# A change to a kernel

A Trainium2 kernel in raw Bass. Each change is traced through the code before it is run; then its result is given, and at the end why.

## The inputs

From the reference program:

~~~python
kernel_name = 'mk_gnn_resnorm_d1_gnn_r32_53ad30'
_drawn_inputs = setup_inputs
def setup_inputs(seed: int=0):
    np.random.seed(seed)
    _w = jnp.asarray
    def _rec_inputs():
        import jax
        import jax.numpy as jnp
        _gk = jax.random.key(seed)
        x = -0.0005121 + 1.001 * jax.random.normal(jax.random.fold_in(_gk, 1), (3125, 64), jnp.float32)
        _s = jax.random.randint(jax.random.fold_in(_gk, 2), (25000,), 0, 3125, jnp.int32)
        _d = jax.random.randint(jax.random.fold_in(_gk, 3), (25000,), 0, 3125, jnp.int32)
        _loop = jnp.arange(3125, dtype=jnp.int32)
        src = jnp.concatenate([_s, _d, _loop])
        dst = jnp.concatenate([_d, _s, _loop])
        _o = jnp.argsort(dst, stable=True)
        src = src[_o]
        dst = dst[_o]
        edge_weight1 = 0.000614103 + 0.999867 * jax.random.normal(jax.random.fold_in(_gk, 12), (53125, 1), jnp.float32)
        return (x, src, dst, edge_weight1)
    x, src, dst, edge_weight1 = _rec_inputs()
    def _L0_gnn_setup():
        import jax, jax.numpy as jnp
        import numpy as np
        N_NODES = 50000
        N_EDGES = 25000
        IN_C, HID_C, OUT_C = (64, 128, 64)
        def _mp_layer(x, src, dst, edge_attr, W, b):
            n = x.shape[0]
            loops = jnp.arange(n, dtype=src.dtype)
            src2 = jnp.concatenate([src, loops])
            dst2 = jnp.concatenate([dst, loops])
            ea2 = jnp.concatenate([edge_attr, jnp.zeros((n, edge_attr.shape[1]), dtype=edge_attr.dtype)], axis=0)
            x_i = x[dst2]
            x_j = x[src2]
            msg = jnp.concatenate([x_i, x_j, ea2], axis=1) @ W + b
            agg = jax.ops.segment_sum(msg, dst2, num_segments=n)
            return jax.nn.relu(agg)
        key = jax.random.key(seed)
        k = jax.random.split(key, 8)
        x = jax.random.normal(k[0], (N_NODES, IN_C), dtype=jnp.float32)
        edge_index = jax.random.randint(k[1], (2, N_EDGES), 0, N_NODES, dtype=jnp.int64)
        edge_attr = jax.random.normal(k[2], (N_EDGES, 1), dtype=jnp.float32)
        s1 = 1.0 / np.sqrt(2 * IN_C + 1)
        s2 = 1.0 / np.sqrt(2 * HID_C + 1)
        W1 = jax.random.uniform(k[3], (2 * IN_C + 1, HID_C), jnp.float32, -s1, s1)
        b1 = jax.random.uniform(k[4], (HID_C,), jnp.float32, -s1, s1)
        W2 = jax.random.uniform(k[5], (2 * HID_C + 1, OUT_C), jnp.float32, -s2, s2)
        b2 = jax.random.uniform(k[6], (OUT_C,), jnp.float32, -s2, s2)
        return {'x': x, 'edge_index': edge_index, 'edge_attr': edge_attr, 'W1': W1, 'b1': b1, 'W2': W2, 'b2': b2}
    _L0_gnn_all = _L0_gnn_setup()
    _L0_gnn_in = {k: v for k, v in _L0_gnn_all.items() if k in ('W1', 'b1', 'W2', 'b2')}
    del _L0_gnn_all
    return {'x': x, 'src': src, 'dst': dst, 'edge_weight1': edge_weight1, 'L0_gnn_W1': _L0_gnn_in['W1'], 'L0_gnn_b1': _L0_gnn_in['b1'], 'L0_gnn_W2': _L0_gnn_in['W2'], 'L0_gnn_b2': _L0_gnn_in['b2']}
def setup_inputs(seed=0):
    import zlib
    import numpy as np
    out = dict(_drawn_inputs(seed))
    spreads = {}
    factors = {}
    for name, (base, spread) in spreads.items():
        noise = np.random.default_rng([zlib.crc32(name.encode()), seed]).standard_normal(out[name].shape)
        drawn = base * np.exp(spread * noise) if base else spread * noise
        out[name] = jnp.asarray(drawn.astype(out[name].dtype))
    for name, factor in factors.items():
        out[name] = (out[name] * factor).astype(out[name].dtype)
    return out
~~~

## The kernel

This version passes the check below. Parts that the changes do not touch are left out, as marked.

~~~python
import concourse.bass as bass
from concourse import mybir
from contextlib import ExitStack
FP32 = mybir.dt.float32
BF16 = mybir.dt.bfloat16
I32 = mybir.dt.int32
FP16 = mybir.dt.float16
ALU = mybir.AluOpType
ACT = mybir.ActivationFunctionType
AX = mybir.AxisListType
N = 3125
C = 64
HID = 128
Q = 125
G = N // Q
EPS = 1e-5
SLOTS = 128
WD = 5
K = N // WD
J = K // Q
PW = 3 * C
XC = C + 1
XW = 3 * XC
SETS = ((0, 8, 0), (9, 8, 10), (17, 8, 18))
SINGLE = 8
KW = 26
XA = 12
KB = 12
ROUND = 12582912.0
MID = N // 2
BATCHES = ((0, 6), (6, 12), (12, 16), (16, 19), (19, 22), (22, 25))
def gnn(nc, x, x_tiles, dst, edges, edge_attr, W1, b1, W2, b2, out, E):
    EC = E // Q
    BG = max(b - a for a, b in BATCHES)
    with ExitStack() as ctx:
        def sb(name, shape, dt):
            return ctx.enter_context(nc.sbuf_tensor(name, shape, dt))
        def pb(name, shape, dt):
            return ctx.enter_context(nc.psum_tensor(name, shape, dt))
        def sem(name):
            return ctx.enter_context(nc.semaphore(name))
        se_dram = nc.dram_tensor("se_scratch", [N], FP32, kind="Internal").ap()
# ... lines 43 to 46 left out
        ident = sb("ident", [128, 128], FP32)
        ident16 = sb("ident16", [128, Q], BF16)
        iota2 = sb("iota2", [128, SLOTS, 2], BF16)
        thr = sb("thr", [Q, J], FP32)
# ... lines 51 to 56 left out
        adj = sb("adj", [128, G * G * Q + 1], BF16)
        adj4 = adj[:, 0:G * G * Q].rearrange("p (g h e) -> p g h e", g=G, h=G)
        free = [G * G * Q]
        def tail(shape, dt):
            n = 1
            for s in shape[1:]:
                n *= s
            n *= 2 if dt in (FP32, I32) else 1
            free[0] -= n + n % 2
            ap = adj[0:shape[0], free[0] - free[0] % 2:free[0] - free[0] % 2 + n]
            free[0] -= free[0] % 2
            if dt is not BF16:
                ap = ap.bitcast(dt)
            if len(shape) == 3:
                ap = ap.rearrange("p (a b) -> p a b", a=shape[1])
            return ap
        se_w = tail([Q, J, WD], FP32)
        se_junk = tail([Q, J * WD, SLOTS], BF16)
        attrs = tail([Q, J, SLOTS], FP32)
        d_f = tail([Q, J, SLOTS], FP32)
        sums_group = free[0] // (G * Q)
        x_rest = tail([Q, G, C], FP32)
        dst_rows = tail([Q, EC + 2], I32)
        rows16 = tail([Q, EC + 1], FP16)
        edge_of = tail([Q, J, 2], FP32)
        block_of = tail([Q, J], FP32)
        iota5 = tail([Q, Q], FP32)
        thr_mid = tail([Q, J], FP32)
        past = tail([Q, J, Q], FP32)
        pick = tail([Q, J, Q], FP16)
        ones = tail([Q, EC], BF16)
        brows = tail([KB, HID + C], FP32)
        brest = tail([KB, 2, HID + C], FP32)
        bpart = tail([KB, 3, HID + C], BF16)
        junk = tail([Q, J, EC], BF16)
        cnt2 = tail([Q, J], FP32)
        off_idx = tail([Q, J], I32)
        pairs = tail([Q, J, 2 * SLOTS], I32)
        hi_q = tail([Q, J, SLOTS], FP32)
        lo_f = tail([Q, J, SLOTS], FP32)
        hi_f = tail([Q, J, SLOTS], FP32)
        w_f = tail([Q, J, SLOTS], FP32)
        p_f = tail([Q, J, SLOTS], FP32)
        m_f = tail([Q, J, SLOTS], FP32)
        key_f = tail([Q, J, SLOTS], FP32)
        assert free[0] // (G * Q) > 5 and sums_group > 5 * (J - 1) + 2
        keyl = sb("keyl", [128, G, KW], BF16)
        keyr = sb("keyr", [128, G, KW], BF16)
        ohl = [sb(f"ohl{s}", [128, 5 if s == 0 else 4, Q, 2], BF16) for s in range(3)]
        ohr = [sb(f"ohr{s}", [128, 5 if s == 0 else 4, G * WD, 2], BF16) for s in range(3)]
        x3_flat = sb("x3", [Q, G * XW + 1], BF16)
        x3 = x3_flat[:, 0:G * XW].rearrange("p (g c) -> p g c", g=G)
        z3 = sb("z3", [Q, G, PW], BF16)
        s_sum = sb("s_sum", [Q, XC], FP32)
# ... lines 111 to 119 left out
        def late(shape):
            n = 2
            for d in shape[1:]:
                n *= d
            ap = x3_flat[:, used[0]:used[0] + n].bitcast(FP32)
            used[0] += n
            if len(shape) == 3:
                ap = ap.rearrange("p (a b) -> p a b", a=shape[1])
            return ap
# ... lines 129 to 143 left out
        pset = [pb(f"pset{s}", [128, 2, 512], FP32) for s in range(3)]
        acc = pb("acc", [128, 512], FP32)
        dense = pb("dense", [128, 512], FP32)
        def bank2(g):
            return pset[(g // 2) % 3][:, g % 2, 0:PW]
        MW = C + 2
        BANK_GROUPS = 512 // MW
        NBANK = -(-G // BANK_GROUPS)
        gz_dram = nc.dram_tensor("gz_scratch", [N, C], FP32, kind="Internal").ap()
# ... lines 153 to 155 left out
        free[0] = G * G * Q
# ... lines 157 to 189 left out
        pairs_in = [sem(f"pairs_in{j}") for j in range(J)]
# ... lines 191 to 193 left out
        o_out = [sem("o_out0"), sem("o_out1")]
        consts = sem("consts")
        pick_consts = sem("pick_consts")
        rowsf_ready = sem("rowsf_ready")
        pick_ready = sem("pick_ready")
        rows_done = sem("rows_done")
        pickch = sem("pick_chain")
        off_ready = sem("off_ready")
        key_ready = sem("key_ready")
        keyt_done = sem("keyt_done")
        keys_ready = sem("keys_ready")
        xs_rest = sem("xs_rest")
        xs_ready = sem("xs_ready")
# ... lines 207 to 214 left out
        evac = [sem(f"evac{s}") for s in range(4)]
# ... lines 216 to 224 left out
        zs_ready = sem("zs_ready")
# ... lines 226 to 235 left out
        def _(gp):
# ... lines 237 to 244 left out
            gp.iota(thr_mid, [[Q * WD, J]], base=-MID, channel_multiplier=WD,
                    allow_small_or_imprecise_dtypes=True).then_inc(pick_consts, 1)
            gp.memset(ones[:, :], 1.0).then_inc(pick_consts, 1)
            gp.memset(ident[:, :], 0.0).then_inc(consts, 1)
            gp.wait_ge(consts, 1)
            gp.affine_select(out=ident[:, :], in_=ident[:, :], compare_op=ALU.not_equal, fill=1.0,
                             base=0, pattern=[[-1, 128]], channel_multiplier=1).then_inc(consts, 1)
            gp.wait_ge(consts, 2)
            gp.tensor_copy(ident16[:, :], ident[:, 0:Q]).then_inc(consts, 1)
            gp.memset(ones_f[:, :], 1.0)
            gp.iota(iota2[:, :, :], [[1, SLOTS], [0, 2]], base=0, channel_multiplier=0,
                    allow_small_or_imprecise_dtypes=True).then_inc(consts, 1)
            gp.memset(keyl[:, :, SINGLE + 1:SINGLE + 2], 0.0).then_inc(consts, 1)
            gp.memset(keyr[:, :, SINGLE + 1:SINGLE + 2], 0.0).then_inc(consts, 1)
            gp.memset(x3[:, :, C:XC], 1.0).then_inc(consts, 1)
            gp.memset(x3[:, :, XC + C:2 * XC], 0.0).then_inc(consts, 1)
            gp.memset(x3[:, :, 2 * XC + C:3 * XC], 0.0).then_inc(consts, 1)
            def gather_edges(j):
                gp.wait_ge(off_ready, j + 1)
                gp.indirect_dma_start(pairs[:, j, :], None, edges,
                                      bass.IndirectOffsetOnAxis(off_idx[:, j:j + 1], 0)).then_inc(pairs_in[j], 16)
            def gather_attrs(j):
                gp.indirect_dma_start(attrs[:, j, :], None, edge_attr,
                                      bass.IndirectOffsetOnAxis(off_idx[:, j:j + 1], 0)).then_inc(attrs_in[j], 16)
            gather_edges(0)
            gather_attrs(0)
# ... lines 271 to 276 left out
            def split_sums(j):
# ... lines 278 to 283 left out
                gp.wait_ge(sech, 4 * j + 1)
                gp.tensor_tensor(r[:, :, 0], v, s0[:, :, 0], ALU.subtract).then_inc(sech, 1)
                gp.wait_ge(sech, 4 * j + 2)
                gp.tensor_copy(s1, r[:, :, 0:1].broadcast_to(wide)).then_inc(sech, 1)
                gp.wait_ge(sech, 4 * j + 3)
                gp.tensor_tensor(r[:, :, 1], r[:, :, 0], s1[:, :, 0], ALU.subtract).then_inc(sech, 1)
                gp.wait_ge(sech, 4 * j + 4)
                gp.tensor_copy(s2, r[:, :, 1:2].broadcast_to(wide)).then_inc(se_parts, 1)
# ... lines 292 to 294 left out
            def blink(ins):
                done[0] += 1
                ins.then_inc(bchain, 1)
                gp.wait_ge(bchain, done[0])
# ... lines 299 to 307 left out
            for h in range(G + 1):
# ... lines 309 to 331 left out
                gp.wait_ge(pch, n + 5)
                gp.tensor_tensor(z3[:, d, 2 * C:3 * C], zr[:, :], z3[:, d, C:2 * C], ALU.subtract).then_inc(z3_ready, 1)
                gp.wait_ge(pch, n + 4)
                gp.tensor_tensor(base[:, d, :], t2[:, :], zs[:, 2 * C:3 * C], ALU.add).then_inc(base_ready, 1)
# ... lines 336 to 340 left out
            with gp.If(missed):
                gp.memset(g_free[:, 0:1], 0.0).then_inc(g_sems["base_ready"], 1)
                gp.memset(g_free[:, 1:2], 0.0).then_inc(g_sems["z_stored"], 16)
                gp.memset(g_zero[:, :], 0.0).then_inc(g_sems["consts"], 1)
                gp.memset(g_msg[:, C + 1:C + 2], 1.0).then_inc(g_sems["consts"], 1)
                gp.iota(g_iota[:, :], [[1, N]], base=0, channel_multiplier=0,
                        allow_small_or_imprecise_dtypes=True).then_inc(g_sems["consts"], 1)
                gp.wait_ge(g_sems["loaded"], 16 * 6)
                for layer, table in ((0, x), (1, gz_dram)):
                    if layer:
                        gp.wait_ge(g_sems["z_stored"], 16 * (G + 1))
                    with gp.Fori(0, EC) as c:
                        gp.wait_ge(g_sems[f"chunk_done{layer}"], c + 1)
                        gp.tensor_copy(g_idx[:, :], g_edges[:, bass.ds(c, 1), 0]).then_inc(g_sems["idx_ready"], 1)
                        gp.wait_ge(g_sems["idx_ready"], c + 1 + layer * EC)
                        gp.tensor_copy(g_msg[:, C:C + 1], g_attr[:, bass.ds(c, 1)]).then_inc(g_sems[f"attr_ready{layer}"], 1)
                        gp.indirect_dma_start(g_msg[:, 0:C], None, table,
# ... lines 358 to 364 left out
        def _(dve):
            chain = [0]
            def link(ins):
                chain[0] += 1
                ins.then_inc(dch, 1)
                dve.wait_ge(dch, chain[0])
            dve.wait_ge(dst_in, 16)
            dve.tensor_scalar(rows16[:, 0:EC], dst_rows[:, 2:EC + 2], -float(MID), None, ALU.add).then_inc(rowsf_ready, 1)
            dve.wait_ge(pick_consts, 2)
            dve.tensor_tensor(edge_of, dst_rows[:, 0:2].unsqueeze(1).broadcast_to([Q, J, 2]),
                              block_of.unsqueeze(2).broadcast_to([Q, J, 2]), ALU.subtract).then_inc(pickch, 1)
            dve.wait_ge(pickch, 1)
            def pick_row(j):
                dve.tensor_scalar(past[:, j, :], iota5, edge_of[:, j, 1:2], None, ALU.is_gt).then_inc(pickch, 1)
                dve.wait_ge(pickch, j + 2)
                dve.scalar_tensor_tensor(out=pick[:, j, :], in0=iota5, scalar=edge_of[:, j, 0:1],
                                         in1=past[:, j, :], op0=ALU.is_gt, op1=ALU.subtract).then_inc(pick_ready, 1)
            def row_bank(j):
                return pset[j // 2][0:Q, j % 2, :]
            def offset(j):
                dve.wait_ge(rows_done, j + 1)
                link(dve.scalar_tensor_tensor(out=junk[:, j, :], in0=row_bank(j)[:, 0:EC], scalar=thr_mid[:, j:j + 1],
                                              in1=ones[:, :], op0=ALU.is_lt, op1=ALU.mult,
                                              accum_out=cnt2[:, j:j + 1]))
                dve.scalar_tensor_tensor(out=off_idx[:, j:j + 1], in0=row_bank(j)[:, EC:EC + 1], scalar=float(EC),
                                         in1=cnt2[:, j:j + 1], op0=ALU.mult, op1=ALU.add).then_inc(off_ready, 1)
            pick_row(0)
            pick_row(1)
            dve.wait_ge(pick_consts, 6)
            offset(0)
            for j in range(2, J):
                pick_row(j)
            dve.wait_ge(consts, 2)
            dve.tensor_reduce(bmask[:, :], ident[0:KB, 0:KB].rearrange("p (a b) -> p b a", b=3), AX.X, ALU.add)\
               .then_inc(bchain, 1)
            for j in range(1, J):
                offset(j)
            def keys(a, b):
                for j in range(a, b):
                    dve.wait_ge(pairs_in[j], 16)
                    ins = dve.tensor_scalar(d_f[:, j, :], pairs[:, j, 1::2], thr[:, j:j + 1], None, ALU.subtract)
                srcs = pairs[:, a:b, 0::2]
                dve.tensor_scalar(hi_q[:, a:b, :], srcs, 1.0 / Q, 0.5 / Q - 0.5, ALU.mult, ALU.add)
                link(ins)
                link(dve.scalar_tensor_tensor(out=w_f[:, a:b, :], in0=d_f[:, a:b, :], scalar=-float(WD - 1),
                                              in1=d_f[:, a:b, :], op0=ALU.add, op1=ALU.mult))
                link(dve.tensor_scalar(hi_f[:, a:b, :], hi_q[:, a:b, :], ROUND, ROUND, ALU.add, ALU.subtract))
                dve.tensor_scalar(p_f[:, a:b, :], w_f[:, a:b, :], 0.0, 8192.0, ALU.is_gt, ALU.mult)
                link(dve.scalar_tensor_tensor(out=m_f[:, a:b, :], in0=hi_f[:, a:b, :], scalar=float(WD),
                                              in1=d_f[:, a:b, :], op0=ALU.mult, op1=ALU.add))
                dve.scalar_tensor_tensor(out=lo_f[:, a:b, :], in0=hi_f[:, a:b, :], scalar=-float(Q), in1=srcs,
                                         op0=ALU.mult, op1=ALU.add)
                dve.tensor_tensor(key_f[:, a:b, :], m_f[:, a:b, :], p_f[:, a:b, :], ALU.add).then_inc(key_ready, 1)
            def attr_sums(j, r0, r1):
                dve.wait_ge(attrs_in[j], 16)
                for r in range(r0, r1):
                    dve.scalar_tensor_tensor(out=se_junk[:, j * WD + r, :], in0=d_f[:, j, :], scalar=float(r),
                                             in1=attrs[:, j, :], op0=ALU.is_equal, op1=ALU.mult,
                                             accum_out=se_w[:, j, r:r + 1]).then_inc(se_ready, 1)
            def onehots(g, s):
                w0, n, k0 = SETS[s]
                n = n // 2 + (s == 0)
                if g >= 1:
                    dve.wait_ge(built[s], g)
                    if s == 0:
                        dve.wait_ge(built[3], g)
                for oh, key in ((ohl, keyl), (ohr, keyr)):
                    ins = dve.tensor_tensor(
                        out=oh[s][:, :, :, :],
                        in0=iota2[:, 0:Q, :].unsqueeze(1).broadcast_to([128, n, Q, 2]),
                        in1=key[:, g, k0:k0 + 2 * n].rearrange("p (q o k) -> p q o k", o=1, k=2)
                        .broadcast_to([128, n, Q, 2]),
                        op=ALU.is_equal)
                ins.then_inc(oh_ready[s], 1)
            keys(0, 1)
            dve.wait_ge(xs_ready, 2)
            dve.tensor_tensor(x_rest, x_nat[:, :, :], x3[:, :, 0:C], ALU.subtract).then_inc(xs_rest, 1)
            dve.wait_ge(consts, 9)
            dve.wait_ge(keys_ready, 1)
            for s in range(3):
                onehots(0, s)
            dve.wait_ge(xs_ready, 3)
            dve.tensor_tensor(x3[:, :, 2 * XC:2 * XC + C], x_rest, x3[:, :, XC:XC + C], ALU.subtract).then_inc(xs_ready, 1)
            for s in range(3):
                onehots(1, s)
            attr_sums(0, 0, WD)
            keys(1, J)
            for s in range(2):
                onehots(2, s)
            for h in range(G):
                dve.wait_ge(acc_done, h + 1)
                if h >= 1:
                    dve.wait_ge(u_ready, h)
                dve.tensor_reduce(s_sum[:, :], acc[0:Q, 0:XW].rearrange("p (t c) -> p c t", t=3), AX.X, ALU.add)\
                   .then_inc(acc_read, 1)
                if h + 2 < G:
                    onehots(h + 2, 2)
                if h == 0:
                    dve.wait_ge(bchain, 6)
                    r0, r1 = brest[:, 0, :], brest[:, 1, :]
                    link(dve.tensor_scalar(r0, bpart[:, 0, :], bmask[:, 0:1], None, ALU.mult))
                    link(dve.scalar_tensor_tensor(out=r1, in0=bpart[:, 1, :], scalar=bmask[:, 1:2], in1=r0,
                                                  op0=ALU.mult, op1=ALU.add))
                    dve.scalar_tensor_tensor(out=bw[:, :], in0=bpart[:, 2, :], scalar=bmask[:, 2:3], in1=r1,
                                             op0=ALU.mult, op1=ALU.add).then_inc(bw_ready, 1)
                if h + 3 == 5:
                    dve.wait_ge(keys_ready, 3)
                if h + 3 < G:
                    onehots(h + 3, 0)
                    onehots(h + 3, 1)
                if h // 5 + 1 < J and h % 5 < 3:
                    attr_sums(h // 5 + 1, 2 * (h % 5), min(2 * (h % 5) + 2, WD))
            dve.wait_ge(deg_done, G)
            dve.tensor_reduce(deg_sum[:, :], deg[:, :], AX.X, ALU.add).then_inc(deg_ready, 1)
            fc = [0]
            def fpost(ins):
                fc[0] += 1
                ins.then_inc(fch, 1)
            def flink(ins):
                fpost(ins)
                dve.wait_ge(fch, fc[0])
# ... lines 486 to 489 left out
                def bc(t):
                    return t[:, 0:n].unsqueeze(2).broadcast_to([Q, n, C])
# ... lines 492 to 537 left out
            with dve.If(missed):
                chain = [0]
                def link(ins):
                    chain[0] += 1
                    ins.then_inc(g_sems["fin"], 1)
                    dve.wait_ge(g_sems["fin"], chain[0])
                dve.wait_ge(g_sems["consts"], 3)
                dve.wait_ge(g_sems["loaded"], 16 * 6)
                for layer in range(2):
                    with dve.Fori(0, EC) as c:
                        dve.wait_ge(g_sems[f"chunk_done{layer}"], c + 1)
                        dve.tensor_copy(g_dst[:, :], g_edges[:, bass.ds(c, 1), 1]).then_inc(g_sems["dst_ready"], 1)
                        dve.wait_ge(g_sems["dst_ready"], c + 1 + layer * EC)
                        dve.tensor_scalar(g_onehot[:, :], g_iota[:, :], g_dst[:, 0:1], None, ALU.is_equal)\
                           .then_inc(g_sems[f"oh_ready{layer}"], 1)
# ... lines 553 to 559 left out
                    if layer == 0:
                        with dve.Fori(0, G) as g:
# ... lines 562 to 568 left out
                            dve.tensor_scalar(u[:, C:2 * C].unsqueeze(1), x_nat[:, bass.ds(g, 1), :], g_v[:, 0:1], None, ALU.mult)\
                               .then_inc(g_sems["u_ready"], 1)
                            dve.wait_ge(g_sems["zs_ready"], g + 1)
                            dve.scalar_tensor_tensor(out=t1[:, :], in0=dense[0:Q, C:2 * C], scalar=g_v[:, 0:1],
                                                     in1=zs[:, 0:C], op0=ALU.mult, op1=ALU.add).then_inc(g_sems["t1_ready"], 1)
                dve.wait_ge(g_sems["base_ready"], G + 1)
                bc = lambda t: t[:, :].unsqueeze(2).broadcast_to([Q, G, C])
# ... lines 576 to 589 left out
                dve.wait_ge(g_sems["fin_act"], 4)
                link(dve.reciprocal(gm[:, :], gw[:, :]))
                link(dve.tensor_tensor(ge[:, :, :], go[:, :, :], bc(gm), ALU.mult))
        @block.scalar
        def _(act):
            act.preload_act_table_set("natural_log_exp_and_others")
            for i, (a, b) in enumerate(((0, XA), (XA, G))):
                act.wait_ge(xnat_in[i], 16)
                act.activation(x3[:, a:b, 0:C], x_nat[:, a:b, :], ACT.Copy).then_inc(xs_ready, 1)
            def copy_keys(key, bank, g0, n):
                src = bank.rearrange("p (g k) -> p g k", g=n)
                act.activation(key[:, g0:g0 + n, 0:9], src[:, :, 0:9], ACT.Copy)
                return act.activation(key[:, g0:g0 + n, 10:26], src[:, :, 9:25], ACT.Copy)
            act.wait_ge(keyt_done, 1)
            copy_keys(keyl, acc[:, 0:Q], 0, 5)
            copy_keys(keyr, acc[:, Q:2 * Q], 0, 5).then_inc(keys_ready, 1)
            act.wait_ge(xs_rest, 1)
            act.activation(x3[:, :, XC:XC + C], x_rest, ACT.Copy).then_inc(xs_ready, 1)
            def evacuate(g, s):
                if g == sums_group and s == 0:
                    for j in range(J):
                        act.wait_ge(se_out[j], 16)
                act.wait_ge(built[s], g + 1)
                if s == 3:
                    w0 = SINGLE * WD
                    act.activation(adj4[0:Q, g, :, w0:w0 + WD],
                                   dense[0:Q, 0:G * WD].rearrange("p (h e) -> p h e", h=G), ACT.Copy)\
                       .then_inc(evac[3], 1)
                else:
                    w0 = SETS[s][0] * WD
                    act.activation(adj4[0:Q, g, :, w0:w0 + 8 * WD].rearrange("p h (b e) -> p b h e", b=2),
                                   pset[s][0:Q, :, 0:4 * WD * G].rearrange("p b (h e) -> p b h e", h=G), ACT.Copy)\
                       .then_inc(evac[s], 1)
            for g in range(-1, G + 1):
                h = g - 1
                b = g + 1 < G
                if b:
                    evacuate(g + 1, 0)
                    evacuate(g + 1, 3)
                if h >= 0:
                    act.wait_ge(t_ready, h + 1)
                    act.activation(ut[:, :], dense[:, 0:Q], ACT.Copy)
                    act.activation(vt[:, :], dense[0:KB, Q:2 * Q], ACT.Copy).then_inc(ut_ready, 1)
                if b:
                    evacuate(g + 1, 1)
                if h >= 0:
                    act.wait_ge(h_ready, h + 1)
                    act.activation(ht[:, :], dense[:, 256:256 + Q], ACT.Relu).then_inc(ht_ready, 1)
                if b:
                    evacuate(g + 1, 2)
                if h >= 0:
                    act.wait_ge(zp_ready, h + 1)
                    if h >= 1:
                        act.wait_ge(base_ready, h)
                    act.activation(zs[:, :], dense[0:Q, 0:3 * C], ACT.Copy).then_inc(zs_ready, 1)
                if g == 0:
                    for i, key in enumerate((keyl, keyr)):
                        act.wait_ge(keyt_done, 2 + i)
                        copy_keys(key, dense[:, 0:4 * Q], 5, G - 5).then_inc(keys_ready, 1)
            na = 0
            for i, (a, b) in enumerate(BATCHES):
                n = b - a
                act.wait_ge(fch, at["shifted", i])
                act.activation(f_e[:, 0:n, :], f_o[:, 0:n, :], ACT.Exp).then_inc(fact, 1)
                act.wait_ge(fch, at["sums", i])
# ... lines 655 to 664 left out
            with act.If(missed):
                with act.Fori(0, G) as g:
                    act.wait_ge(g_sems["t_ready"], g + 1)
                    act.activation(ut[:, :], dense[:, 0:Q], ACT.Copy)
                    act.activation(g_vt, dense[0:2, Q:2 * Q], ACT.Copy).then_inc(g_sems["ut_ready"], 1)
                    act.wait_ge(g_sems["h_ready"], g + 1)
                    act.activation(ht[:, :], dense[:, 256:256 + Q], ACT.Relu).then_inc(g_sems["ht_ready"], 1)
                    act.wait_ge(g_sems["zp_ready"], g + 1)
                    act.wait_ge(g_sems["base_ready"], g + 1)
                    act.wait_ge(g_sems["z_stored"], 16 * (g + 1))
                    act.activation(zs[:, :], dense[0:Q, 0:3 * C], ACT.Copy).then_inc(g_sems["zs_ready"], 1)
                act.wait_ge(g_sems["fin"], 4)
                act.activation(ge[:, :, :], go[:, :, :], ACT.Exp).then_inc(g_sems["fin_act"], 1)
# ... lines 678 to 684 left out
        def _(pe):
            pe.wait_ge(rowsf_ready, 1)
            pe.wait_ge(pick_consts, 3)
            for j in range(J):
                pe.wait_ge(pick_ready, j + 1)
                pe.matmul(pset[j // 2][0:Q, j % 2, 0:EC + 1], pick[:, j, :], rows16, start=True, stop=True)\
                  .then_inc(rows_done, 1)
            pe.wait_ge(consts, 2)
            pe.wait_ge(key_ready, 1)
            pe.transpose(acc[:, 0:Q], lo_f[:, 0, :], ident[0:Q, 0:Q])
            pe.transpose(acc[:, Q:2 * Q], key_f[:, 0, :], ident[0:Q, 0:Q]).then_inc(keyt_done, 1)
            def build(g, s):
                if g >= 1:
                    pe.wait_ge(evac[s], g)
                pe.wait_ge(oh_ready[s], g + 1)
                for i in range(8):
                    ins = pe.matmul(
                        pset[s][0:Q, i // 4, 0:4 * WD * G].rearrange("p (h e) -> p h e", h=G)[:, :, i % 4 * WD:(i % 4 + 1) * WD],
                        ohl[s][:, i // 2, :, i % 2], ohr[s][:, i // 2, :, i % 2], start=True, stop=True)
                ins.then_inc(built[s], 1)
            def build_single(g):
                pe.wait_ge(oh_ready[0], g + 1)
                if g >= 3:
                    pe.wait_ge(zs_ready, g - 2)
                elif g >= 1:
                    pe.wait_ge(evac[3], g)
                    pe.wait_ge(keys_ready, 3 if g == 2 else 1)
                pe.matmul(dense[0:Q, 0:G * WD], ohl[0][:, 4, :, 0], ohr[0][:, 4, :, 0], start=True, stop=True)\
                  .then_inc(built[3], 1)
            def layer1(g, h0, h1):
                if h0 == 0:
                    pe.wait_ge(evac[2], g + 1)
                    if g == 0:
                        pe.wait_ge(keys_ready, 1)
                    if g >= 1:
                        pe.wait_ge(acc_read, g)
                for h in range(h0, h1):
                    ins = pe.matmul(acc[0:Q, 0:XW], adj4[0:Q, g, h, :], x3[:, h, :],
                                    start=(h == 0), stop=(h == G - 1))
                if h1 == G:
                    ins.then_inc(acc_done, 1)
            def layer2(g, h0, h1):
                for h in range(h0, h1):
                    ins = pe.matmul(bank2(g)[0:Q, :], adj4[0:Q, g, h, :], z3[:, h, :],
                                    start=(h == 0), stop=(h == G - 1))
                if h1 == G:
                    ins.then_inc(acc2_done, 1)
            for g in range(-1, G + 1):
# ... lines 733 to 738 left out
                if g == G - 1:
                    pe.wait_ge(evac[0], G)
                    pe.wait_ge(z3_ready, 8)
                    layer2(0, 0, 8)
                if l:
                    layer1(g, 0, 8)
                if b:
                    build_single(g + 1)
                if b:
                    build(g + 1, 1)
                if l:
                    layer1(g, 8, 11)
                if g == G:
                    pe.wait_ge(z3_ready, 16)
                    layer2(0, 8, 16)
                if d:
# ... lines 755 to 757 left out
                    if h + 2 < G:
                        pe.wait_ge(evac[3], h + 3)
                    else:
                        pe.wait_ge(zs_ready, h)
                    pe.transpose(dense[:, 0:Q], u[:, :], ident[0:Q, 0:Q])
                    pe.matmul(dense[0:KB, Q:2 * Q], stats[:, h, :], ident16[0:Q, :], start=True, stop=True)\
# ... lines 764 to 771 left out
                if d:
# ... lines 773 to 776 left out
                    pe.matmul(dense[:, 256:256 + Q], w1c[:, :], ut[:, :], start=True, stop=False)
                    pe.matmul(dense[:, 256:256 + Q], bw[:, 0:HID], vt[:, :], start=False, stop=True).then_inc(h_ready, 1)
                if l:
                    layer1(g, 17, G)
                if g == G:
                    layer2(1, 0, 8)
                if g == 0:
                    pe.wait_ge(key_ready, 2)
                    pe.wait_ge(evac[3], 2)
                    for i, key in enumerate((lo_f, key_f)):
                        if i == 1:
                            pe.wait_ge(keys_ready, 2)
                        for j in range(1, J):
                            ins = pe.transpose(dense[:, (j - 1) * Q:j * Q], key[:, j, :], ident[0:Q, 0:Q])
                        ins.then_inc(keyt_done, 1)
                if d:
                    pe.wait_ge(ht_ready, h + 1)
                    pe.matmul(dense[0:Q, 0:2 * C], ht[:, :], w2c[:, :], start=True, stop=True)
                    pe.matmul(dense[0:Q, 2 * C:3 * C], vt[:, :], bw[:, HID:HID + C], start=True, stop=True).then_inc(zp_ready, 1)
            layer2(1, 8, G - 2)
            layer2(2, 0, G - 2)
# ... lines 798 to 800 left out
            for g in range(3, G):
# ... lines 802 to 804 left out
                if g == BATCHES[0][1]:
                    pe.wait_ge(deg_ready, 1)
                    pe.wait_ge(zs_ready, G)
                    pe.matmul(dense[0:1, 0:1], deg_sum[:, :], ones_f[:, :], start=True, stop=True).then_inc(degs_ready, 1)
            pe.wait_ge(flag_ready, 1)
            pe.wait_ge(o_out[0], 16 * ((len(BATCHES) + 1) // 2))
            pe.wait_ge(o_out[1], 16 * (len(BATCHES) // 2))
            missed = pe.value_load(flag[0:1, 0:1], min_val=0, max_val=1)
            with pe.If(missed):
                pe.wait_ge(g_sems["consts"], 3)
                pe.wait_ge(g_sems["loaded"], 16 * 6)
                for layer in range(2):
# ... lines 817 to 833 left out
                    if layer == 0:
                        with pe.Fori(0, G) as g:
                            pe.wait_ge(g_sems["u_ready"], 2 * g + 2)
                            pe.transpose(dense[:, 0:Q], u[:, :], ident[0:Q, 0:Q])
                            pe.transpose(dense[0:2, Q:2 * Q], g_v[:, :], ident[0:Q, 0:Q]).then_inc(g_sems["t_ready"], 1)
                            pe.wait_ge(g_sems["ut_ready"], g + 1)
                            pe.matmul(dense[:, 256:256 + Q], w1c[:, :], ut[:, :], start=True, stop=False)
                            pe.matmul(dense[:, 256:256 + Q], g_bw1, g_vt, start=False, stop=True).then_inc(g_sems["h_ready"], 1)
                            pe.wait_ge(g_sems["ht_ready"], g + 1)
                            pe.matmul(dense[0:Q, 0:2 * C], ht[:, :], w2c[:, :], start=True, stop=True)
                            pe.matmul(dense[0:Q, 2 * C:3 * C], g_vt, g_bw2, start=True, stop=True).then_inc(g_sems["zp_ready"], 1)
        @block.sync
        def _(sp):
            sp.dma_start(dst_rows, dst).then_inc(dst_in, 16)
            sp.wait_ge(dst_in, 16)
            sp.dma_start(x_nat[:, 0:XA, :], x_tiles[:, 0:XA, :]).then_inc(xnat_in[0], 16)
            sp.dma_start(x_nat[:, XA:G, :], x_tiles[:, XA:G, :]).then_inc(xnat_in[1], 16)
            sp.dma_start(w1c[0:C, :], W1[C:2 * C, :]).then_inc(w_in, 16)
            sp.dma_start(w1c[C:2 * C, :], W1[0:C, :]).then_inc(w_in, 16)
            sp.dma_start(w2c[:, 0:C], W2[HID:2 * HID, :]).then_inc(w_in, 16)
            sp.dma_start(w2c[:, C:2 * C], W2[0:HID, :]).then_inc(w_in, 16)
            for col, n, b, w in ((0, HID, b1, W1[2 * C:2 * C + 1, :]), (HID, C, b2, W2[2 * HID:2 * HID + 1, :])):
                sp.dma_start(brows[0:3, col:col + n], b.rearrange("(a n) -> a n", a=1).broadcast_to([3, n])).then_inc(b_in, 16)
                sp.dma_start(brows[3:KB, col:col + n], w.broadcast_to([KB - 3, n])).then_inc(b_in, 16)
            with nc.allow_non_contiguous_dma(reason="one number per node"):
                for j in range(J):
                    sp.wait_ge(se_ready, (j + 1) * WD)
                    sp.dma_start(se_dram[j * Q * WD:(j + 1) * Q * WD].rearrange("(p r) -> p r", r=WD), se_w[:, j, :])\
                      .then_inc(se_out[j], 16)
                    sp.wait_ge(se_out[j], 16)
                    sp.dma_start(se[:, 5 * j:5 * j + 5],
                                 se_dram[j * Q * WD:(j + 1) * Q * WD].rearrange("(g q) -> q g", q=Q))\
                      .then_inc(se_in[j], 16)
            for i, (a, b) in enumerate(BATCHES):
                sp.wait_ge(fch, at["stored", i])
                sp.dma_start(out[a * Q:b * Q, :].rearrange("(g q) c -> q g c", q=Q),
                             f_v[i % 2][:, 0:b - a, :]).then_inc(o_out[i % 2], 16)
            sp.wait_ge(flag_ready, 1)
            sp.wait_ge(o_out[0], 16 * ((len(BATCHES) + 1) // 2))
            sp.wait_ge(o_out[1], 16 * (len(BATCHES) // 2))
            missed = sp.value_load(flag[0:1, 0:1], min_val=0, max_val=1)
            with sp.If(missed):
                sp.dma_start(g_edges[:, :, :], edges[0:E, :].rearrange("(p j) t -> p j t", p=Q)).then_inc(g_sems["loaded"], 16)
                sp.dma_start(g_attr[:, :], edge_attr[0:E, 0].rearrange("(p j) -> p j", p=Q)).then_inc(g_sems["loaded"], 16)
                for t, b, w in ((g_bw1, b1, W1[2 * C:2 * C + 1, :]), (g_bw2, b2, W2[2 * HID:2 * HID + 1, :])):
                    sp.dma_start(t[0:1, :], b.rearrange("(a n) -> a n", a=1)).then_inc(g_sems["loaded"], 16)
                    sp.dma_start(t[1:2, :], w).then_inc(g_sems["loaded"], 16)
                with sp.Fori(0, G) as g:
                    sp.wait_ge(g_sems["zs_ready"], g + 1)
                    sp.dma_start(gz_dram[bass.ds(g * Q, Q), :], zs[:, 0:C]).then_inc(g_sems["z_stored"], 16)
                sp.wait_ge(g_sems["fin"], 13)
                sp.dma_start(out.rearrange("(g q) c -> q g c", q=Q), ge[:, :, :]).then_inc(g_sems["out_stored"], 16)
                sp.wait_ge(g_sems["out_stored"], 16)
def kernel(x, src, dst, edge_weight1, L0_gnn_W1, L0_gnn_b1, L0_gnn_W2, L0_gnn_b2):
# ... lines 888 to 892 left out
    E = src.shape[0]
# ... lines 894 to 897 left out
    dst_rows = _np.concatenate([_np.concatenate([[-1], first])[:, None], _np.concatenate([first, [N]])[:, None],
                                _np.asarray(dst).reshape(Q, -1)], axis=1).astype(_np.int32)
    attr = _np.concatenate([_np.asarray(edge_weight1)[:, 0], _np.zeros(128, _np.float32)])[:, None]
    x_tiles = _np.asarray(x).reshape(G, Q, C).transpose(1, 0, 2)
    for name, a in (("x", x), ("x_tiles", x_tiles), ("dst", dst_rows), ("edges", edges), ("edge_attr", attr), ("W1", L0_gnn_W1), ("b1", L0_gnn_b1),
# ... lines 903 to 905 left out
        args.append(nc.dram_tensor(f"in_{name}", a.shape, _mybir.dt.from_np(a.dtype), kind="ExternalInput").ap())
    out = nc.dram_tensor("out_0", [N, C], _mybir.dt.float32, kind="ExternalOutput").ap()
# ... lines 908 to 911 left out
~~~

## The check

Each version is built for the chip and then run in the instruction-level simulator with its race detector on. The run must end, and the outputs must be finite and agree with the reference within bounds. A version can fail by a data race, a semaphore race, a deadlock, NaN or inf, wrong values, a read of memory that it has not written, or a refusal by the build. The simulator fills memory that was never written with NaN and refuses most reads of bytes that still belong to an earlier tile. The race detector takes semaphore waits and drains, with what follows from them, as order. Queue order serves between TensorE's matmuls and transposes, except in the row-tile case below; on another engine it does not order a compute instruction's write after an earlier compute instruction's read, whatever the distance. It also counts as data races, when nothing orders them, two engines on one PSUM bank and 32-partition quadrant, reads included; two matmuls from different row tiles of one tiling mode into one bank and quadrant; and two Pool instructions in which different Q7 cores both read or both write the same 16 partitions, the cores being counted from each operand's start partition. A wait on an engine's compute instruction covers its earlier compute instructions. Most reads of SBUF or PSUM bytes last written under another tensor's name are refused, padding included.

## Change 1, to the kernel above

~~~diff
--- before.py
+++ after.py
@@ -75,14 +75,24 @@
         attrs = tail([Q, J, SLOTS], FP32)
         d_f = tail([Q, J, SLOTS], FP32)
         sums_group = free[0] // (G * Q)
+        pairs = tail([Q, J, 2 * SLOTS], I32)
+        hi_q = tail([Q, J, SLOTS], FP32)
+        lo_f = tail([Q, J, SLOTS], FP32)
+        hi_f = tail([Q, J, SLOTS], FP32)
+        w_f = tail([Q, J, SLOTS], FP32)
+        p_f = tail([Q, J, SLOTS], FP32)
+        m_f = tail([Q, J, SLOTS], FP32)
+        key_f = tail([Q, J, SLOTS], FP32)
+        assert free[0] // (G * Q) > 5 * (J - 2) + 2
         x_rest = tail([Q, G, C], FP32)
         dst_rows = tail([Q, EC + 2], I32)
         rows16 = tail([Q, EC + 1], FP16)
         edge_of = tail([Q, J, 2], FP32)
         block_of = tail([Q, J], FP32)
-        iota5 = tail([Q, Q], FP32)
+        row16 = tail([Q, J, EC + 1], FP16)
+        iota5 = tail([Q, Q], FP16)
         thr_mid = tail([Q, J], FP32)
-        past = tail([Q, J, Q], FP32)
+        past = tail([Q, J, Q], FP16)
         pick = tail([Q, J, Q], FP16)
         ones = tail([Q, EC], BF16)
         brows = tail([KB, HID + C], FP32)
@@ -91,17 +101,9 @@
         junk = tail([Q, J, EC], BF16)
         cnt2 = tail([Q, J], FP32)
         off_idx = tail([Q, J], I32)
-        pairs = tail([Q, J, 2 * SLOTS], I32)
-        hi_q = tail([Q, J, SLOTS], FP32)
-        lo_f = tail([Q, J, SLOTS], FP32)
-        hi_f = tail([Q, J, SLOTS], FP32)
-        w_f = tail([Q, J, SLOTS], FP32)
-        p_f = tail([Q, J, SLOTS], FP32)
-        m_f = tail([Q, J, SLOTS], FP32)
-        key_f = tail([Q, J, SLOTS], FP32)
         assert free[0] // (G * Q) > 5 and sums_group > 5 * (J - 1) + 2
-        keyl = sb("keyl", [128, G, KW], BF16)
-        keyr = sb("keyr", [128, G, KW], BF16)
+        keys = sb("keys", [128, 2, G, KW], BF16)
+        keyl, keyr = keys[:, 0, :, :], keys[:, 1, :, :]
         ohl = [sb(f"ohl{s}", [128, 5 if s == 0 else 4, Q, 2], BF16) for s in range(3)]
         ohr = [sb(f"ohr{s}", [128, 5 if s == 0 else 4, G * WD, 2], BF16) for s in range(3)]
         x3_flat = sb("x3", [Q, G * XW + 1], BF16)
@@ -197,6 +199,7 @@
         rowsf_ready = sem("rowsf_ready")
         pick_ready = sem("pick_ready")
         rows_done = sem("rows_done")
+        rows_copied = sem("rows_copied")
         pickch = sem("pick_chain")
         off_ready = sem("off_ready")
         key_ready = sem("key_ready")
@@ -254,8 +257,7 @@
             gp.memset(ones_f[:, :], 1.0)
             gp.iota(iota2[:, :, :], [[1, SLOTS], [0, 2]], base=0, channel_multiplier=0,
                     allow_small_or_imprecise_dtypes=True).then_inc(consts, 1)
-            gp.memset(keyl[:, :, SINGLE + 1:SINGLE + 2], 0.0).then_inc(consts, 1)
-            gp.memset(keyr[:, :, SINGLE + 1:SINGLE + 2], 0.0).then_inc(consts, 1)
+            gp.memset(keys[:, :, :, SINGLE + 1:SINGLE + 2], 0.0).then_inc(consts, 1)
             gp.memset(x3[:, :, C:XC], 1.0).then_inc(consts, 1)
             gp.memset(x3[:, :, XC + C:2 * XC], 0.0).then_inc(consts, 1)
             gp.memset(x3[:, :, 2 * XC + C:3 * XC], 0.0).then_inc(consts, 1)
@@ -382,11 +384,16 @@
             def row_bank(j):
                 return pset[j // 2][0:Q, j % 2, :]
             def offset(j):
-                dve.wait_ge(rows_done, j + 1)
-                link(dve.scalar_tensor_tensor(out=junk[:, j, :], in0=row_bank(j)[:, 0:EC], scalar=thr_mid[:, j:j + 1],
+                if j == 0:
+                    dve.wait_ge(rows_done, 1)
+                    row = row_bank(0)
+                else:
+                    dve.wait_ge(rows_copied, j)
+                    row = row16[:, j, :]
+                link(dve.scalar_tensor_tensor(out=junk[:, j, :], in0=row[:, 0:EC], scalar=thr_mid[:, j:j + 1],
                                               in1=ones[:, :], op0=ALU.is_lt, op1=ALU.mult,
                                               accum_out=cnt2[:, j:j + 1]))
-                dve.scalar_tensor_tensor(out=off_idx[:, j:j + 1], in0=row_bank(j)[:, EC:EC + 1], scalar=float(EC),
+                dve.scalar_tensor_tensor(out=off_idx[:, j:j + 1], in0=row[:, EC:EC + 1], scalar=float(EC),
                                          in1=cnt2[:, j:j + 1], op0=ALU.mult, op1=ALU.add).then_inc(off_ready, 1)
             pick_row(0)
             pick_row(1)
@@ -397,24 +404,24 @@
             dve.wait_ge(consts, 2)
             dve.tensor_reduce(bmask[:, :], ident[0:KB, 0:KB].rearrange("p (a b) -> p b a", b=3), AX.X, ALU.add)\
                .then_inc(bchain, 1)
-            for j in range(1, J):
+            for j in range(1, J - 1):
                 offset(j)
-            def keys(a, b):
-                for j in range(a, b):
-                    dve.wait_ge(pairs_in[j], 16)
-                    ins = dve.tensor_scalar(d_f[:, j, :], pairs[:, j, 1::2], thr[:, j:j + 1], None, ALU.subtract)
-                srcs = pairs[:, a:b, 0::2]
-                dve.tensor_scalar(hi_q[:, a:b, :], srcs, 1.0 / Q, 0.5 / Q - 0.5, ALU.mult, ALU.add)
+            def key_distances(j):
+                dve.wait_ge(pairs_in[j], 16)
+                ins = dve.tensor_scalar(d_f[:, j, :], pairs[:, j, 1::2], thr[:, j:j + 1], None, ALU.subtract)
+                dve.tensor_scalar(hi_q[:, j, :], pairs[:, j, 0::2], 1.0 / Q, 0.5 / Q - 0.5, ALU.mult, ALU.add)
                 link(ins)
-                link(dve.scalar_tensor_tensor(out=w_f[:, a:b, :], in0=d_f[:, a:b, :], scalar=-float(WD - 1),
-                                              in1=d_f[:, a:b, :], op0=ALU.add, op1=ALU.mult))
-                link(dve.tensor_scalar(hi_f[:, a:b, :], hi_q[:, a:b, :], ROUND, ROUND, ALU.add, ALU.subtract))
-                dve.tensor_scalar(p_f[:, a:b, :], w_f[:, a:b, :], 0.0, 8192.0, ALU.is_gt, ALU.mult)
-                link(dve.scalar_tensor_tensor(out=m_f[:, a:b, :], in0=hi_f[:, a:b, :], scalar=float(WD),
-                                              in1=d_f[:, a:b, :], op0=ALU.mult, op1=ALU.add))
-                dve.scalar_tensor_tensor(out=lo_f[:, a:b, :], in0=hi_f[:, a:b, :], scalar=-float(Q), in1=srcs,
+            def key_tiles(j):
+                link(dve.scalar_tensor_tensor(out=w_f[:, j, :], in0=d_f[:, j, :], scalar=-float(WD - 1),
+                                              in1=d_f[:, j, :], op0=ALU.add, op1=ALU.mult))
+                link(dve.tensor_scalar(hi_f[:, j, :], hi_q[:, j, :], ROUND, ROUND, ALU.add, ALU.subtract))
+            def key_sums(j):
+                dve.tensor_scalar(p_f[:, j, :], w_f[:, j, :], 0.0, 8192.0, ALU.is_gt, ALU.mult)
+                link(dve.scalar_tensor_tensor(out=m_f[:, j, :], in0=hi_f[:, j, :], scalar=float(WD),
+                                              in1=d_f[:, j, :], op0=ALU.mult, op1=ALU.add))
+                dve.scalar_tensor_tensor(out=lo_f[:, j, :], in0=hi_f[:, j, :], scalar=-float(Q), in1=pairs[:, j, 0::2],
                                          op0=ALU.mult, op1=ALU.add)
-                dve.tensor_tensor(key_f[:, a:b, :], m_f[:, a:b, :], p_f[:, a:b, :], ALU.add).then_inc(key_ready, 1)
+                dve.tensor_tensor(key_f[:, j, :], m_f[:, j, :], p_f[:, j, :], ALU.add).then_inc(key_ready, 1)
             def attr_sums(j, r0, r1):
                 dve.wait_ge(attrs_in[j], 16)
                 for r in range(r0, r1):
@@ -436,21 +443,24 @@
                         .broadcast_to([128, n, Q, 2]),
                         op=ALU.is_equal)
                 ins.then_inc(oh_ready[s], 1)
-            keys(0, 1)
+            key_distances(0)
+            key_tiles(0)
+            key_sums(0)
             dve.wait_ge(xs_ready, 2)
             dve.tensor_tensor(x_rest, x_nat[:, :, :], x3[:, :, 0:C], ALU.subtract).then_inc(xs_rest, 1)
-            dve.wait_ge(consts, 9)
+            dve.wait_ge(consts, 8)
             dve.wait_ge(keys_ready, 1)
             for s in range(3):
                 onehots(0, s)
             dve.wait_ge(xs_ready, 3)
             dve.tensor_tensor(x3[:, :, 2 * XC:2 * XC + C], x_rest, x3[:, :, XC:XC + C], ALU.subtract).then_inc(xs_ready, 1)
+            attr_sums(0, 0, WD)
             for s in range(3):
                 onehots(1, s)
-            attr_sums(0, 0, WD)
-            keys(1, J)
+            offset(J - 1)
             for s in range(2):
                 onehots(2, s)
+            key_distances(1)
             for h in range(G):
                 dve.wait_ge(acc_done, h + 1)
                 if h >= 1:
@@ -467,11 +477,18 @@
                                                   op0=ALU.mult, op1=ALU.add))
                     dve.scalar_tensor_tensor(out=bw[:, :], in0=bpart[:, 2, :], scalar=bmask[:, 2:3], in1=r1,
                                              op0=ALU.mult, op1=ALU.add).then_inc(bw_ready, 1)
-                if h + 3 == 5:
-                    dve.wait_ge(keys_ready, 3)
+                j = h // 5 + 1
+                if j < J and h % 5 == 0:
+                    key_tiles(j)
                 if h + 3 < G:
+                    if (h + 3) % 5 == 0:
+                        dve.wait_ge(keys_ready, 1 + (h + 3) // 5)
                     onehots(h + 3, 0)
+                    if j < J and h % 5 == 0:
+                        key_sums(j)
                     onehots(h + 3, 1)
+                if j + 1 < J and h % 5 == 4:
+                    key_distances(j + 1)
                 if h // 5 + 1 < J and h % 5 < 3:
                     attr_sums(h // 5 + 1, 2 * (h % 5), min(2 * (h % 5) + 2, WD))
             dve.wait_ge(deg_done, G)
@@ -593,16 +610,20 @@
         @block.scalar
         def _(act):
             act.preload_act_table_set("natural_log_exp_and_others")
+            def copy_row(j):
+                act.wait_ge(rows_done, j + 1)
+                act.activation(row16[:, j, :], pset[j // 2][0:Q, j % 2, 0:EC + 1], ACT.Copy).then_inc(rows_copied, 1)
+            for j in range(1, J):
+                copy_row(j)
             for i, (a, b) in enumerate(((0, XA), (XA, G))):
                 act.wait_ge(xnat_in[i], 16)
                 act.activation(x3[:, a:b, 0:C], x_nat[:, a:b, :], ACT.Copy).then_inc(xs_ready, 1)
-            def copy_keys(key, bank, g0, n):
-                src = bank.rearrange("p (g k) -> p g k", g=n)
-                act.activation(key[:, g0:g0 + n, 0:9], src[:, :, 0:9], ACT.Copy)
-                return act.activation(key[:, g0:g0 + n, 10:26], src[:, :, 9:25], ACT.Copy)
-            act.wait_ge(keyt_done, 1)
-            copy_keys(keyl, acc[:, 0:Q], 0, 5)
-            copy_keys(keyr, acc[:, Q:2 * Q], 0, 5).then_inc(keys_ready, 1)
+            def copy_keys(bank, j):
+                src = bank.rearrange("p (t g k) -> p t g k", t=2, g=5)
+                act.wait_ge(keyt_done, j + 1)
+                act.activation(keys[:, :, 5 * j:5 * j + 5, 0:9], src[:, :, :, 0:9], ACT.Copy)
+                act.activation(keys[:, :, 5 * j:5 * j + 5, 10:26], src[:, :, :, 9:25], ACT.Copy).then_inc(keys_ready, 1)
+            copy_keys(acc[:, 0:2 * Q], 0)
             act.wait_ge(xs_rest, 1)
             act.activation(x3[:, :, XC:XC + C], x_rest, ACT.Copy).then_inc(xs_ready, 1)
             def evacuate(g, s):
@@ -625,6 +646,8 @@
                 b = g + 1 < G
                 if b:
                     evacuate(g + 1, 0)
+                    if g % 5 == 2 and g // 5 + 1 < J:
+                        copy_keys(dense[:, 0:2 * Q], g // 5 + 1)
                     evacuate(g + 1, 3)
                 if h >= 0:
                     act.wait_ge(t_ready, h + 1)
@@ -642,10 +665,6 @@
                     if h >= 1:
                         act.wait_ge(base_ready, h)
                     act.activation(zs[:, :], dense[0:Q, 0:3 * C], ACT.Copy).then_inc(zs_ready, 1)
-                if g == 0:
-                    for i, key in enumerate((keyl, keyr)):
-                        act.wait_ge(keyt_done, 2 + i)
-                        copy_keys(key, dense[:, 0:4 * Q], 5, G - 5).then_inc(keys_ready, 1)
             na = 0
             for i, (a, b) in enumerate(BATCHES):
                 n = b - a
@@ -708,7 +727,7 @@
                     pe.wait_ge(zs_ready, g - 2)
                 elif g >= 1:
                     pe.wait_ge(evac[3], g)
-                    pe.wait_ge(keys_ready, 3 if g == 2 else 1)
+                    pe.wait_ge(keys_ready, 1)
                 pe.matmul(dense[0:Q, 0:G * WD], ohl[0][:, 4, :, 0], ohr[0][:, 4, :, 0], start=True, stop=True)\
                   .then_inc(built[3], 1)
             def layer1(g, h0, h1):
@@ -742,9 +761,17 @@
                     layer2(0, 0, 8)
                 if l:
                     layer1(g, 0, 8)
-                if b:
+                j = g // 5 + 1
+                if g % 5 == 2 and j < J:
+                    pe.wait_ge(key_ready, j + 1)
+                    pe.wait_ge(zs_ready, g - 1)
+                    pe.transpose(dense[:, 0:Q], lo_f[:, j, :], ident[0:Q, 0:Q])
+                    pe.transpose(dense[:, Q:2 * Q], key_f[:, j, :], ident[0:Q, 0:Q]).then_inc(keyt_done, 1)
+                    build(g + 1, 1)
+                    pe.wait_ge(keys_ready, j + 1)
                     build_single(g + 1)
-                if b:
+                elif b:
+                    build_single(g + 1)
                     build(g + 1, 1)
                 if l:
                     layer1(g, 8, 11)
@@ -780,15 +807,6 @@
                     layer1(g, 17, G)
                 if g == G:
                     layer2(1, 0, 8)
-                if g == 0:
-                    pe.wait_ge(key_ready, 2)
-                    pe.wait_ge(evac[3], 2)
-                    for i, key in enumerate((lo_f, key_f)):
-                        if i == 1:
-                            pe.wait_ge(keys_ready, 2)
-                        for j in range(1, J):
-                            ins = pe.transpose(dense[:, (j - 1) * Q:j * Q], key[:, j, :], ident[0:Q, 0:Q])
-                        ins.then_inc(keyt_done, 1)
                 if d:
                     pe.wait_ge(ht_ready, h + 1)
                     pe.matmul(dense[0:Q, 0:2 * C], ht[:, :], w2c[:, :], start=True, stop=True)
~~~

### Trace

1. Hunks in order.
- Tail layout: `pairs` to `key_f` move directly below `d_f`; `row16` is new; `iota5` and `past` become FP16; there is a new assert.
- `keyl`/`keyr` become views of one `keys` tensor.
- `rows_copied` is a new semaphore.
- Two key memsets become one, so `consts` reaches 8.
- `offset(j)` reads `row16` for j >= 1, and `offset(4)` moves later.
- `keys(a, b)` splits into `key_distances`, `key_tiles` and `key_sums`, spread over the h loop.
- `attr_sums(0)` moves before `onehots(1, s)`.
- ACT gains `copy_row`, and `copy_keys` now runs per j.
- PE transposes keys per j at g = 2, 7, 12, 17; the g == 0 block goes.

2. Layout in 2-byte elements, with adj rows of 3125. `d_f` starts at 72314, so `sums_group` = 23. `pairs` starts at 69754, then seven buffers of 1280 bring `key_f` to 60794. 60794 // 3125 = 19 > 17, so the assert holds. Next: `x_rest` 57594, `dst_rows` 56740, `rows16` 56314, `edge_of` 56294, `block_of` 56284, `row16` 54154, `iota5` 54028, `thr_mid` 54018, `past` 53392, `pick` 52766, `ones` 52340, `brows` 51956, `brest` 51188, `bpart` 50612, `junk` 48486, `cnt2` 48476, `off_idx` 48466. That is row 15, which is > 5. The build's asserts hold.

3. Is `key_f` overwritten before its last read? Row 19 is written by `evacuate(19, s)` at ACT g = 18, behind `built[s]` >= 20. Those builds follow the PE transposes of g = 17, and PE completes matmuls in order. The DVE reads of `w_f`, `hi_f` and `pairs` for j = 4 end before `key_ready` 5, on which PE waited. Closed.

4. Early buffers in rows 15 to 18: `pick`, `row16`, `x_rest`, `bpart` and `brest` are last read before or in DVE h = 0. `evacuate(15, 0)` needs `oh_ready[0]` 16, issued at h = 12. Closed for these.

5. `off_idx[:, 4]` lies at 48474, offset 1599 in row 15: h = 12, e = 99, the s = 2 range 85..124. `evacuate(15, 2)` needs `oh_ready[2]` 16, from DVE h = 13. `pairs_in[4]` is awaited at h = 14 and `attrs_in[4]` at h = 15. Before the change `off_idx` stood at 61368, row 19, behind both waits. Can the last gathers still be reading offsets? The descriptors of a GpSimd DMA are computed by the Q7 cores, as the Trainium skill's DMA page says, so the indices are read when Pool handles the instruction. ACT awaits `base_ready` for earlier h, incremented by Pool instructions issued after the gathers if the left-out gathers precede the h loop. If the read counts as Pool's own, that wait covers it. If it counts as lasting until DMA completion, nothing printed orders it. This remains an open risk of kind B.

6. Row copies. PE writes pset banks for j = 0..4. ACT reads j = 1..4 after `rows_done` j + 1, DVE reads only bank 0 of `pset[0]`, so no two engines share a bank unordered. `build(0, s)` waits `oh_ready[s]`, behind DVE's `keys_ready` 1, an ACT increment after all four copies. Closed. DVE waits `rows_copied` j before `row16[:, j, :]`, so 1..4 match the four increments.

7. Precision. `rows16` values are within ±1563, exact in FP16, and the one-hot matmul keeps them. The offset is formed in FP32 as block × 425 + count. `iota5` must compare against values in a block of 625; multiples of 5 to 620 are exact in FP16. `past` holds 0 or 1. The `iota5` fill is left out.

8. Constants. Increments: ident 1, select 2, ident16 3, iota2 4, keys 5, x3 6, 7, 8. `dve.wait_ge(consts, 8)` matches and is the full set. Column 9 of both key halves is written by the single memset, under the name `keys`.

9. Key chain on DVE. `link(ins)` waits for `d_f` while `hi_q` was issued after it. Is `hi_q` complete before `hi_f` reads it? The link on `w_f`, a later instruction, covers it. `p_f` reads `w_f` after its link; `m_f` and `lo_f` read `hi_f` after its link; `key_f` follows the link on `m_f`, which covers `p_f`. Closed. `attr_sums(j)` reads `d_f[j]` after its link as well.

10. Trips. j = 1: distances before the loop, tiles and sums at h = 0, `key_ready` 2. PE g = 2 waits `key_ready` 2 and `zs_ready` 1. Middle j = 2: distances at h = 4, sums at h = 5, PE g = 7 waits `key_ready` 3 and `zs_ready` 6. Last j = 4: h = 14, h = 15, PE g = 17. DVE waits `keys_ready` 2 at h = 2, 3 at h = 7, 5 at h = 17. `acc_done` h + 1 already follows PE's own `keys_ready` wait. No cycle.

11. `dense` at g = 2: the last user is `zp` of h = 0, read by ACT into `zs`; `zs_ready` 1 closes it. ACT order is `evacuate(3, 0)`, `copy_keys` on `keyt_done` 2, `evacuate(3, 3)`. PE order is transposes, `build(3, 1)`, `keys_ready` 2, `build_single(3)`. `build(3, 1)` needs `evac[1]` 3 and `oh_ready[1]` 4 from h = 0. Both are reachable. The removed block's `evac[3]` 2 wait is kept by `build_single(2)`.

12. `copy_keys` shapes: 250 columns = 2 × 5 × 25, into [128, 2, 5, 9] and [128, 2, 5, 16]; three free dims, FP32 PSUM to BF16 SBUF, legal on ACT. It writes groups 5j..5j+4, while DVE reads groups below 5j. Disjoint.

13. Does delaying `offset(4)` hang Pool? `gather_edges(4)` waits `off_ready` 5, which needs `rows_copied` 4 and `built[s]` 1, from PE's first builds. Neither depends on Pool work after that gather. DVE meets `bchain` 6 only at h = 0, after `offset(4)`. Lines between the gathers are left out, but edges and attrs of j = 0 are printed as issued first. Closed on the printed lines.

14. Weighing: every wait and count closes, and values stay exact. The riskiest new access is `evacuate(15, 2)` over `off_idx`, closed by Pool's later `base_ready` increments if the index read belongs to the Pool instruction; otherwise it would be a data race. The forecast is a pass with that reservation.

Verdict before the run: it passes the check (chance of passing: 66 in 100).

### Result

The version failed with a data race.

~~~text
RaceCondition: Single-core race (core 0)
WRITE(adj) without proper synchronization with prior op READ(adj) that updates attrs_in4 to 16, but this WRITE only waited on attrs_in4 >= 0.
Prior Instruction I-105 :  PL DMACopy out=[dt.float32@adj_set+37309:[[39063, 125], [1, 128]]] in=[dt.float32@in_edge_attr_set:[[1, 53253], [1, 1]], dt.int32@adj_set+24237:[[39063, 125], [1, 1]], R[Pool_last_index_103]] queue=qPoolDynamic mode=Copy oob_is_err=True cce_op=AluOpType.bypass single_packet=False ant_dge_precooked=False  update:S[attrs_in4]+=16
Current Instruction I-1957 : ACT Activation wait:S[built2]>=16 out=[dt.bfloat16@adj_set+46960:[[78126, 125], [20, 2], [125, 25], [1, 20]]] in=[dt.float32@pset2_set:[[1024, 125], [512, 2], [1, 500]], 0, 1, 0] func=ActivationFunctionType.Copy  update:S[evac2]++1
~~~

## Trying a fix

Step 5 names the fault: the prior read at `adj_set+24237` (int32 units) is its 48474, column 4 of `off_idx`, and `built2` >= 16 is `evacuate(15, 2)`. The wait on `pairs_in[4]`, too, comes only at h = 14. Allocating `off_idx` above `pairs` puts its overwrite behind both waits.

~~~diff
--- before.py
+++ after.py
@@ -76,4 +76,5 @@
         d_f = tail([Q, J, SLOTS], FP32)
         sums_group = free[0] // (G * Q)
+        off_idx = tail([Q, J], I32)
         pairs = tail([Q, J, 2 * SLOTS], I32)
         hi_q = tail([Q, J, SLOTS], FP32)
@@ -101,5 +102,4 @@
         junk = tail([Q, J, EC], BF16)
         cnt2 = tail([Q, J], FP32)
-        off_idx = tail([Q, J], I32)
         assert free[0] // (G * Q) > 5 and sums_group > 5 * (J - 1) + 2
         keys = sb("keys", [128, 2, G, KW], BF16)
~~~

`off_idx` moves to 69744, row 22. Its overwrites need `oh_ready[0]` or `oh_ready[2]` at 23, from h = 19 and 20, after the waits on `pairs_in[4]` at h = 14 and `attrs_in[4]` at h = 15. Buffers from `pairs` to `cnt2` drop by 10 elements: `key_f` at 60784 stays in row 19, and the total is unchanged. A pass is likely; a later race in rows 16 to 24 could still have been hidden. Chance of passing: 86 in 100.

The patched version passed the check.

The run confirms that the new place of `off_idx` removes the reported race, and no hidden one showed; the patched version was not run on a chip. The place given before the run was wrong: allocated straight after `d_f`, `off_idx` starts at 72314 - 10 = 72304, row 23, and 69744 is where `pairs` now starts. Its offset in the row is 429 (h = 3, e = 54..63), so the evacuation that overwrites it is `evacuate(23, 1)`, which needs `oh_ready[1]` 24, from h = 20, still after both waits. It cures the fault with waits already there and keeps the whole change. The message named the `attrs` gather alone. `evacuate(15, 2)` could instead wait for `pairs_in[4]` and `attrs_in[4]`.

## Why change 1 failed

The deciding rule comes from the message: an indirect DMA's index read counts until that DMA's completion semaphore reaches its count. Before the change, DVE's waits for the gathers preceded the one-hots on which row 19 depends; row 15 is reused sooner.

Whether a chip is harmed is unclear (not run): the Trainium skill's DMA page has Q7 cores compute the descriptors of a DMA issued from GpSimd.

The trace in hindsight. Steps 5 and 14 went wrong in the weighing. Step 5 found the bytes, the write and the late waits, and left a data race open; step 14 then forecast a pass on the condition that "the index read belongs to the Pool instruction", which no printed line establishes.

The printed code argued against relying on it. `gather_edges` and `gather_attrs` put their increments on `pairs_in[j]` and `attrs_in[j]`, the completion semaphores of the DMAs that have `off_idx` as an operand. The Trainium skill's DMA page gives the completion semaphore as the ordering that a kernel author has. The `base_ready` increments awaited there come from Pool compute instructions, and Pool had waited for nothing that shows the last `attrs` gather complete, so they say nothing of that DMA's completion. Step 5's own trips, h = 13 for the one-hots against h = 14 and h = 15 for the waits, were enough to forecast a data race.

Steps 2, 8, 9 and 10 hold: the layout sums, the eight `consts` increments, the key chain and the `keys_ready` trips.

To carry over. When a layout change moves the index tensor of an indirect DMA under memory that is reused later, check that the first overwriting instruction follows a wait or an explicit drain that shows that DMA complete, such as a wait on its own completion semaphore, for the last gather too; a semaphore from later Pool compute does not show that the DMA has completed unless Pool had learned it by a wait or an explicit drain.
